# A change to a kernel

A Trainium2 kernel in raw Bass. Each change is traced through the code before it is run; then its result is given, and at the end why.

## The kernel

This version passes the check below. Lines that stand in the diff are not repeated here, as marked.

~~~python
from contextlib import ExitStack
import concourse.bass as bass
from concourse import mybir
ALU = mybir.AluOpType
ACT = mybir.ActivationFunctionType
AX = mybir.AxisListType
F32 = mybir.dt.float32
BF16 = mybir.dt.bfloat16
I32 = mybir.dt.int32
P = 128
BLOCK = 16
PER_CHUNK = 4
CHUNK = PER_CHUNK * P
LN_EPS = 1e-5
SCALE_FLOOR = 1e-12
TIE = 1.0 + 2.0 ** -21
SHIFT = 2.0 ** 22
LEAST = 1.5 * 2.0 ** 22
NEG_HIGH, NEG_LOW = -9984.0, -16.0
RSQRT_MAGIC = 1597463007.0
def layer_kernel(nc, x, wq, bq, wk, bk, wv, bv, wo, bo, w_gate, w_up, w_down, out):
    batches, seq, d = x.shape
    inner = w_gate.shape[0]
    tiles = batches * seq // P
    per_batch = seq // P
    chunks = tiles // PER_CHUNK
    k_parts = -(-inner // P)
    padded = k_parts * P
    last_part = inner - (k_parts - 1) * P
    blocks_h = inner // BLOCK
    blocks_x = CHUNK // BLOCK
    e_scale = float(d) ** -0.5
# ... lines 33 to 42 stand in the diff
        if 2 <= i <= tiles + 1:
            fills.append(("hT", i - 2))
        if 1 <= i <= tiles:
# ... lines 46 to 56 stand in the diff
        def sem(name):
            return ctx.enter_context(nc.semaphore(name))
        x_sb = sb("x_sb", [P, tiles, d])
        wq_sb, wk_sb, wv_sb, wo_sb = (sb(n, [P, d]) for n in ("wq_sb", "wk_sb", "wv_sb", "wo_sb"))
        bq_col, bk_col, bv_col, bq_scaled = (sb(n, [P, 1]) for n in ("bq_col", "bk_col", "bv_col", "bq_scaled"))
        bo_all = sb("bo_all", [P, d])
        w_raw = sb("w_raw", [P, 3, padded])
        w_norm = sb("w_norm", [P, 3, padded])
        w_magic = sb("w_magic", [P, 3, padded], BF16)
        w_q = sb("w_q", [P, 3, padded])
        w_T = sb("w_T", [P, 3, padded])
        w_stat = sb("w_stat", [P, 3, 4, padded // BLOCK])
        ident = sb("ident", [P, P])
        ident_bf = sb("ident_bf", [P, P], BF16)
        mask = sb("mask", [P, 2, P], BF16)
        stats = sb("stats", [P, tiles, 6])
        mean_var = sb("mean_var", [P, tiles, 2])
        var_eps = sb("var_eps", [P, tiles])
        rstd = sb("rstd", [P, 2, tiles])
        newton = sb("newton", [P, 2, tiles])
        xn = sb("xn", [P, tiles * d])
        xn_T = sb("xn_T", [P, tiles * P])
        x_norm = sb("x_norm", [P, tiles * d])
        x_magic = sb("x_magic", [P, tiles * d], BF16)
        x_q = sb("x_q", [P, tiles * d])
        xq_T = sb("xq_T", [P, tiles * P])
        x_stat = sb("x_stat", [P, chunks, 4, blocks_x])
        q_T = sb("q_T", [P, tiles * P])
        k_T = sb("k_T", [P, tiles * P])
        v_T = sb("v_T", [P, tiles * P])
        v_sb = sb("v_sb", [P, tiles * d])
        neg_max = sb("neg_max", [P, tiles])
        row_sum = sb("row_sum", [P, tiles])
        row_inv = sb("row_inv", [P, tiles])
# ... lines 91 to 99 stand in the diff
        h_sb = sb("h_sb", [P, 2, inner])
        h_norm = sb("h_norm", [P, 2, inner])
        h_magic = sb("h_magic", [P, 2, inner], BF16)
        h_round = sb("h_round", [P, 2, inner])
        h_q = sb("h_q", [P, 2, padded])
        h_T = sb("h_T", [P, 2, padded])
        h_stat = sb("h_stat", [P, 2, 4, blocks_h])
        scores = ctx.enter_context(nc.psum_tensor("scores", [P, seq], F32))
        gate = ctx.enter_context(nc.psum_tensor("gate", [P, 512], F32))
        up = ctx.enter_context(nc.psum_tensor("up", [P, 512], F32))
        z_ps = ctx.enter_context(nc.psum_tensor("z_ps", [P, 512], F32))
        shared = [ctx.enter_context(nc.psum_tensor(f"shared{n}", [P, 512], F32)) for n in range(3)]
        x_loaded = [sem(f"x_loaded{c}") for c in range(chunks)]
        ffn_weights_loaded = [sem(f"ffn_weights_loaded{n}") for n in range(3)]
        attn_weights_loaded = sem("attn_weights_loaded")
        bo_loaded = sem("bo_loaded")
        wo_loaded = sem("wo_loaded")
        cleared = sem("cleared")
        rows_cleared = sem("rows_cleared")
        constants_ready = sem("constants_ready")
        bank_filled = sem("bank_filled")
        bank_copied = sem("bank_copied")
        bias_scaled = sem("bias_scaled")
        stats_done = sem("stats_done")
        rstd_steps = sem("rstd_steps")
        xn_done = sem("xn_done")
        scores_done = sem("scores_done")
        max_done = sem("max_done")
        exp_done = sem("exp_done")
        sum_inverted = sem("sum_inverted")
        z_done = sem("z_done")
        z_scaled = sem("z_scaled")
        gate_up_done = sem("gate_up_done")
        tanh_done = sem("tanh_done")
        gated_done = sem("gated_done")
        h_done = sem("h_done")
        xffn_done = sem("xffn_done")
        out_done = sem("out_done")
        stored = sem("stored")
        class Quant:
            def __init__(self, kind, src, norm, magic, rounded, q, stat, factor):
                self.src, self.norm, self.magic, self.rounded, self.q, self.stat = src, norm, magic, rounded, q, stat
                self.factor = factor
                self.amax_done = sem(f"{kind}_amax_done")
                self.scales_done = sem(f"{kind}_scales_done")
                self.inverse_done = sem(f"{kind}_inverse_done")
                self.normed_done = sem(f"{kind}_normed_done")
                self.magic_done = sem(f"{kind}_magic_done")
                self.sum_done = sem(f"{kind}_sum_done")
                self.rounded_done = sem(f"{kind}_rounded_done")
                self.quantised_done = sem(f"{kind}_quantised_done")
        def by_block(ap):
            return ap.rearrange("p (b j) -> p b j", j=BLOCK)
        def spread(ap, n):
            return ap.rearrange("p (b o) -> p b o", o=1).to_broadcast([P, n, BLOCK])
        wide = [padded, padded, inner]
        w_quant = Quant("w", [w_raw[:, n, :wide[n]] for n in range(3)], [w_norm[:, n, :wide[n]] for n in range(3)],
                        [w_magic[:, n, :wide[n]] for n in range(3)], [w_norm[:, n, :wide[n]] for n in range(3)],
                        [w_q[:, n, :wide[n]] for n in range(3)],
                        [[w_stat[:, n, k, :wide[n] // BLOCK] for k in range(4)] for n in range(3)], 1.0)
        def of_chunk(t):
            return [t[:, c * CHUNK:(c + 1) * CHUNK] for c in range(chunks)]
        x_quant = Quant("x", of_chunk(xn), of_chunk(x_norm), of_chunk(x_magic), of_chunk(x_norm), of_chunk(x_q),
                        [[x_stat[:, c, k, :] for k in range(4)] for c in range(chunks)], 1.0)
        h_quant = Quant("h", [h_sb[:, i % 2, :] for i in range(tiles)], [h_norm[:, i % 2, :] for i in range(tiles)],
                        [h_magic[:, i % 2, :] for i in range(tiles)], [h_round[:, i % 2, :] for i in range(tiles)],
                        [h_q[:, i % 2, :inner] for i in range(tiles)],
                        [[h_stat[:, i % 2, k, :] for k in range(4)] for i in range(tiles)], 2.0)
        def tile_cols(t, i):
            return t[:, i * P:(i + 1) * P]
        block = ctx.enter_context(nc.Block())
        @block.sync
        def _(sp):
            for c in range(chunks):
                sp.dma_start(x_sb[:, c * PER_CHUNK:(c + 1) * PER_CHUNK, :],
                             x_rows[:, c * PER_CHUNK:(c + 1) * PER_CHUNK, :]).then_inc(x_loaded[c], 16)
                if c == 0:
                    for t, w in ((wq_sb, wq), (wk_sb, wk), (wv_sb, wv)):
                        sp.dma_start(t[:, :], w).then_inc(attn_weights_loaded, 16)
                    for t, b in ((bq_col, bq), (bk_col, bk), (bv_col, bv)):
# ... lines 180 to 188 stand in the diff
            pool.memset(w_q[:, 2, inner:padded], 0.0).then_inc(cleared, 1)
            pool.memset(h_q[:, :, inner:padded], 0.0).then_inc(cleared, 1)
            pool.memset(ident[:, :], 0.0).then_inc(cleared, 1)
            pool.memset(ident_bf[:, :], 0.0).then_inc(cleared, 1)
            pool.memset(mask[:, :, :], 0.0).then_inc(cleared, 1)
            pool.wait_ge(cleared, 5)
            for t in (ident, ident_bf):
                pool.affine_select(out=t[:, :], in_=t[:, :], compare_op=ALU.not_equal, fill=1.0, base=0,
                                   pattern=[[-1, P]], channel_multiplier=1).then_inc(constants_ready, 1)
            for n, value in enumerate((NEG_HIGH, NEG_LOW)):
                pool.affine_select(out=mask[:, n, :], in_=mask[:, n, :], compare_op=ALU.is_ge, fill=value, base=0,
                                   pattern=[[-1, P]], channel_multiplier=1).then_inc(constants_ready, 1)
            def normalise(q, j):
                pool.wait_ge(q.inverse_done, j + 1)
                if q is h_quant and j >= 2:
                    pool.wait_ge(q.rounded_done, j - 1)
                n = q.stat[j][2].shape[1]
                pool.tensor_tensor(by_block(q.norm[j]), by_block(q.src[j]), spread(q.stat[j][2], n),
                                   ALU.mult).then_inc(q.normed_done, 1)
            def dequantise(q, j):
                pool.wait_ge(q.rounded_done, j + 1)
                if q is h_quant and j >= 2:
                    pool.wait_ge(bank_filled, place[("hT", j - 2)] + 1)
                n = q.stat[j][3].shape[1]
                pool.tensor_tensor(by_block(q.q[j]), by_block(q.rounded[j]), spread(q.stat[j][3], n),
# ... lines 214 to 222 stand in the diff
            normalise(x_quant, 0)
            for n in range(3):
                dequantise(w_quant, n)
            dequantise(x_quant, 0)
            for i in range(steps):
                if 1 <= i <= tiles:
                    dequantise(h_quant, i - 1)
                if i >= 3:
# ... lines 231 to 241 stand in the diff
                whole = (k_parts - 1) * P
                act.dma_start(w_raw[:, n, 0:whole].rearrange("p (t k) -> p t k", k=d),
                              w[0:whole, :].rearrange("(t p) k -> p t k", p=P)).then_inc(ffn_weights_loaded[n], 16)
                act.dma_start(w_raw[0:last_part, n, whole:padded], w[whole:inner, :]).then_inc(ffn_weights_loaded[n], 16)
            act.dma_start(w_raw[:, 2, 0:inner], w_down).then_inc(ffn_weights_loaded[2], 16)
            def empty(key, dst, src=slice(0, CHUNK), func=ACT.Copy, **kw):
                n = place[key]
                act.wait_ge(bank_filled, n + 1)
                act.activation(dst, shared[n % 3][:, src], func, **kw).then_inc(bank_copied, 1)
            def magic(q, j):
                act.wait_ge(q.normed_done, j + 1)
# ... lines 253 to 270 stand in the diff
            for n, key in enumerate(("wgT", "wuT", "wdT")):
                empty((key, 0), w_T[:, n, :], slice(0, padded))
# ... lines 273 to 320 stand in the diff
                for c in range(first // PER_CHUNK, last // PER_CHUNK):
                    dve.wait_ge(x_loaded[c], 16)
                    for t in range(c * PER_CHUNK, (c + 1) * PER_CHUNK):
                        dve.bn_stats(stats[:, t, :], x_sb[:, t, :]).then_inc(stats_done, 1)
                for t in range(first, last):
                    dve.wait_ge(stats_done, last + first if first == 0 else 2 * first + (last - first))
                    dve.bn_aggr(mean_var[:, t, :], stats[:, t, :]).then_inc(stats_done, 1)
                dve.wait_ge(stats_done, 2 * last)
                base = 0 if first == 0 else 12
                cols = slice(first, last)
                v, half = var_eps[:, cols], newton[:, 0, cols]
                count = [base]
                def then(ins):
                    count[0] += 1
                    ins.then_inc(rstd_steps, 1)
                    dve.wait_ge(rstd_steps, count[0])
                then(dve.tensor_scalar(v, mean_var[:, cols, 1], LN_EPS, None, ALU.add))
                then(dve.tensor_scalar(half.bitcast(I32), v.bitcast(I32), 1, None, ALU.logical_shift_right))
                then(dve.tensor_scalar(rstd[:, 0, cols].bitcast(I32), half.bitcast(I32), -1.0, RSQRT_MAGIC,
                                       ALU.mult, ALU.add))
                for k in range(3):
                    y, new = rstd[:, k % 2, cols], rstd[:, (k + 1) % 2, cols]
                    then(dve.tensor_tensor(newton[:, 0, cols], y, y, ALU.mult))
                    then(dve.scalar_tensor_tensor(newton[:, 1, cols], newton[:, 0, cols], -0.5, v, ALU.mult, ALU.mult))
                    then(dve.scalar_tensor_tensor(new, newton[:, 1, cols], 1.5, y, ALU.add, ALU.mult))
            def layer_norm(c):
                for t in range(c * PER_CHUNK, (c + 1) * PER_CHUNK):
                    dve.tensor_scalar(tile_cols(xn, t), x_sb[:, t, :], mean_var[:, t, 0:1], rstd[:, 1, t:t + 1],
                                      ALU.subtract, ALU.mult).then_inc(xn_done, 1)
            def block_scales(q, j):
                amax, larger, inverse, negative = q.stat[j]
                if q is h_quant and j >= 2:
                    dve.wait_ge(q.quantised_done, j - 1)
                dve.tensor_reduce(amax, by_block(q.src[j]), AX.X, ALU.max,
                                  apply_absolute_value=True).then_inc(q.amax_done, 1)
                dve.wait_ge(q.amax_done, j + 1)
                f = q.factor
                dve.tensor_scalar(larger, amax, TIE / 6.0, TIE * SCALE_FLOOR * f, ALU.mult,
                                  ALU.max).then_inc(q.scales_done, 1)
                dve.tensor_scalar(negative, amax, -1.0 / (6.0 * f), -SCALE_FLOOR, ALU.mult,
                                  ALU.min).then_inc(q.scales_done, 1)
                dve.wait_ge(q.scales_done, 2 * j + 1)
                dve.reciprocal(inverse, larger).then_inc(q.inverse_done, 1)
            def round_to_grid(q, j):
                dve.wait_ge(q.magic_done, j + 1)
                if q is h_quant and j >= 2:
                    dve.wait_ge(q.quantised_done, j - 1)
                dve.scalar_tensor_tensor(q.rounded[j], q.magic[j], LEAST, q.norm[j], ALU.max,
                                         ALU.add).then_inc(q.sum_done, 1)
                dve.wait_ge(q.sum_done, j + 1)
                dve.scalar_tensor_tensor(q.rounded[j], q.magic[j], LEAST, q.rounded[j], ALU.max,
                                         ALU.subtract).then_inc(q.rounded_done, 1)
            dve.memset(w_raw[last_part:P, 0:2, (k_parts - 1) * P:padded], 0.0).then_inc(rows_cleared, 1)
            layer_stats(0, PER_CHUNK)
            layer_norm(0)
            dve.wait_ge(rows_cleared, 1)
            for n in range(3):
                dve.wait_ge(ffn_weights_loaded[n], 32 if n < 2 else 16)
# ... lines 379 to 410 stand in the diff
                    dve.scalar_tensor_tensor(gated[:, i % 2, :], tanh_g[:, i % 2, :], 1.0, gate[:, :inner],
                                             ALU.add, ALU.mult).then_inc(gated_done, 1)
                    dve.wait_ge(gated_done, i + 1)
                    if i >= 2:
                        dve.wait_ge(h_quant.normed_done, i - 1)
                    dve.tensor_tensor(h_sb[:, i % 2, :], up[:, :inner], gated[:, i % 2, :],
# ... lines 417 to 430 stand in the diff
                n = place[key]
                if n >= 3:
                    pe.wait_ge(bank_copied, n - 2)
                return shared[n % 3]
            def copied(key):
                pe.wait_ge(bank_copied, place[key] + 1)
            def transposes(key, src, parts):
                out_bank = bank(key)
# ... lines 439 to 512 stand in the diff
                    copied(("hT", j))
                    down_bank = bank(("down", j))
                    for k in range(k_parts):
                        rows = P if k < k_parts - 1 else last_part
                        mm = pe.matmul(down_bank[:, :d], h_T[:rows, j % 2, k * P:(k + 1) * P],
# ... lines 518 to 535 stand in the diff
    import numpy as _np
    import concourse.bacc as _bacc
    from concourse import mybir as _mybir
    from concourse.bass_utils import run_bass_kernel_spmd as _run
    nc = _bacc.Bacc("TRN2", target_bir_lowering=False, num_devices=1)
    arrays, args = {}, []
    for name in _INS:
        a = _np.ascontiguousarray(inputs[name])
        arrays[f"in_{name}_dram"] = a
        args.append(nc.dram_tensor(f"in_{name}_dram", a.shape, _mybir.dt.from_np(a.dtype), kind="ExternalInput").ap())
    x = inputs['L0_attn_x']
    args.append(nc.dram_tensor("out_0_dram", tuple(x.shape), _mybir.dt.from_np(_np.dtype('float32')),
                               kind="ExternalOutput").ap())
    layer_kernel(nc, *args)
    r = _run(nc, [arrays], core_ids=[0])
    return r.results[0]["out_0_dram"]
~~~

## The check

Each version is built for the chip and then run in the instruction-level simulator with its race detector on. The run must end, and the outputs must be finite and agree with the reference within bounds. A version can fail by a data race, a semaphore race, a deadlock, NaN or inf, wrong values, a read of memory that it has not written, or a refusal by the build. The simulator fills memory that was never written with NaN and refuses most reads of bytes that still belong to an earlier tile. The race detector takes semaphore waits and drains, with what follows from them, as order. Queue order serves between TensorE's matmuls and transposes, except in the row-tile case below; on another engine it does not order a compute instruction's write after an earlier compute instruction's read, whatever the distance. It also counts as data races, when nothing orders them, two engines on one PSUM bank and 32-partition quadrant, reads included; two matmuls from different row tiles of one tiling mode into one bank and quadrant; and two Pool instructions in which different Q7 cores both read or both write the same 16 partitions, the cores being counted from each operand's start partition. A wait on an engine's compute instruction covers its earlier compute instructions. Most reads of SBUF or PSUM bytes last written under another tensor's name are refused, padding included.

## Change 1, to the kernel above

~~~diff
--- before.py
+++ after.py
@@ -33,10 +33,21 @@
     assert d == P and seq % CHUNK == 0
     x_rows = x.rearrange("b s d -> (b s) d").rearrange("(t p) d -> p t d", p=P)
     out_rows = out.rearrange("b s d -> (b s) d").rearrange("(t p) d -> p t d", p=P)
-    fills = [("xnT", 0), ("qT", 0), ("kT", 0), ("vT", 0), ("v", 0), ("wgT", 0), ("wuT", 0), ("wdT", 0), ("xqT", 0)]
+    half = per_batch // 2
+    order = [b * per_batch + t for b in range(batches) for n in range(half)
+             for t in ((n, per_batch - 1 - n) if b == 0 else (half + n, half - 1 - n))]
     steps = tiles + 3
-    def halves(i):
-        return -(-(i % per_batch + 1) // 4)
+    ahead = seq // CHUNK
+    def keys_of(p):
+        return order[p] % per_batch + 1
+    def halves(p):
+        return -(-keys_of(p) // 4)
+    def chunk_of_step(i, first):
+        c = i // PER_CHUNK + first
+        return c if c < chunks else None
+    fills = [(k, c) for c in range(ahead) for k in ("xnT", "qT", "kT", "vT", "v")]
+    fills += [("wgT", 0), ("wuT", 0), ("wdT", 0), ("xqT", 0)]
+    qkv_of_step = {0: ("xnT",), 1: ("qT", "kT"), 2: ("vT",), 3: ("v",)}
     for i in range(steps):
         if 1 <= i <= tiles:
             fills += [(f"pT{h}", i - 1) for h in range(halves(i - 1))]
@@ -46,11 +57,13 @@
             fills.append(("yT", i - 1))
         if 2 <= i <= tiles + 1:
             fills.append(("down", i - 2))
-        if i < tiles and i % 4 == 1 and i // 4 + 1 < chunks:
-            fills += [(k, i // 4 + 1) for k in ("xnT", "qT", "kT", "vT", "v")]
-        if i < tiles and i % 4 == 3 and i // 4 + 1 < chunks:
-            fills.append(("xqT", i // 4 + 1))
+        if chunk_of_step(i, ahead) is not None:
+            fills += [(k, chunk_of_step(i, ahead)) for k in qkv_of_step[i % PER_CHUNK]]
+        if chunk_of_step(i, 1) is not None and i % PER_CHUNK == 3:
+            fills.append(("xqT", chunk_of_step(i, 1)))
     place = {key: n for n, key in enumerate(fills)}
+    outs_of_step = [[t for t in range(tiles) if max(order.index(t) + 2, t + 3) == i] for i in range(steps)]
+    out_order = [t for ts in outs_of_step for t in ts]
     with ExitStack() as ctx:
         def sb(name, shape, dt=F32):
             return ctx.enter_context(nc.sbuf_tensor(name, shape, dt))
@@ -91,9 +104,9 @@
         p_sb = sb("p_sb", [P, 2, seq])
         p_T = sb("p_T", [P, 2, seq])
         y_T = sb("y_T", [P, 2, P])
-        z_sb = sb("z_sb", [P, 2, d])
+        z_sb = sb("z_sb", [P, tiles, d])
         ffn_sb = sb("ffn_sb", [P, 2, d])
-        x_ffn = sb("x_ffn", [P, 2, d])
+        x_ffn = sb("x_ffn", [P, tiles, d])
         out_sb = sb("out_sb", [P, tiles, d])
         tanh_g = sb("tanh_g", [P, 2, inner])
         gated = sb("gated", [P, 2, inner])
@@ -180,9 +193,9 @@
                         sp.dma_start(t[:, :], b.rearrange("(p o) -> p o", o=1)).then_inc(attn_weights_loaded, 16)
                     sp.dma_start(wo_sb[:, :], wo).then_inc(wo_loaded, 16)
             sp.dma_start(bo_all[:, :], bo.rearrange("(o n) -> o n", o=1).to_broadcast([P, d])).then_inc(bo_loaded, 16)
-            for i in range(tiles):
-                sp.wait_ge(out_done, i + 1)
-                sp.dma_start(out_rows[:, i, :], out_sb[:, i, :]).then_inc(stored, 16)
+            for n, t in enumerate(out_order):
+                sp.wait_ge(out_done, n + 1)
+                sp.dma_start(out_rows[:, t, :], out_sb[:, t, :]).then_inc(stored, 16)
             sp.wait_ge(stored, 16 * tiles)
         @block.gpsimd
         def _(pool):
@@ -214,9 +227,7 @@
                                    ALU.mult).then_inc(q.quantised_done, 1)
             def add_ffn(i):
                 pool.wait_ge(bank_copied, place[("down", i)] + 1)
-                if i >= 2:
-                    pool.wait_ge(out_done, i - 1)
-                pool.tensor_tensor(x_ffn[:, i % 2, :], ffn_sb[:, i % 2, :], x_sb[:, i, :],
+                pool.tensor_tensor(x_ffn[:, i, :], ffn_sb[:, i % 2, :], x_sb[:, i, :],
                                    ALU.add).then_inc(xffn_done, 1)
             for n in range(3):
                 normalise(w_quant, n)
@@ -231,11 +242,11 @@
                     add_ffn(i - 3)
                 if i < tiles:
                     normalise(h_quant, i)
-                if i < tiles and i // 4 + 1 < chunks:
-                    if i % 4 == 0:
-                        normalise(x_quant, i // 4 + 1)
-                    if i % 4 == 2:
-                        dequantise(x_quant, i // 4 + 1)
+                c = chunk_of_step(i, 1)
+                if c is not None and i % PER_CHUNK == 0:
+                    normalise(x_quant, c)
+                if c is not None and i % PER_CHUNK == 2:
+                    dequantise(x_quant, c)
         @block.scalar
         def _(act):
             for n, w in enumerate((w_gate, w_up)):
@@ -253,18 +264,24 @@
                 if q is h_quant and j >= 2:
                     act.wait_ge(q.rounded_done, j - 1)
                 act.activation(q.magic[j], q.norm[j], ACT.Abs, scale=SHIFT).then_inc(q.magic_done, 1)
-            def chunk_qkv(c):
+            def empty_qkv(kind, c):
                 cols = slice(c * CHUNK, (c + 1) * CHUNK)
-                empty(("xnT", c), xn_T[:, cols])
-                if c == 0:
-                    act.wait_ge(attn_weights_loaded, 16 * 6)
-                    act.activation(bq_scaled[:, :], bq_col[:, :], ACT.Copy, scale=e_scale).then_inc(bias_scaled, 1)
-                    act.wait_ge(bias_scaled, 1)
-                empty(("qT", c), q_T[:, cols], func=ACT.Relu, bias=bq_scaled[:, :], scale=e_scale)
-                empty(("kT", c), k_T[:, cols], func=ACT.Relu, bias=bk_col[:, :])
-                empty(("vT", c), v_T[:, cols], func=ACT.Relu, bias=bv_col[:, :])
-                empty(("v", c), v_sb[:, cols])
-            chunk_qkv(0)
+                if kind == "xnT":
+                    empty(("xnT", c), xn_T[:, cols])
+                if kind == "qT":
+                    empty(("qT", c), q_T[:, cols], func=ACT.Relu, bias=bq_scaled[:, :], scale=e_scale)
+                if kind == "kT":
+                    empty(("kT", c), k_T[:, cols], func=ACT.Relu, bias=bk_col[:, :])
+                if kind == "vT":
+                    empty(("vT", c), v_T[:, cols], func=ACT.Relu, bias=bv_col[:, :])
+                if kind == "v":
+                    empty(("v", c), v_sb[:, cols])
+            act.wait_ge(attn_weights_loaded, 16 * 6)
+            act.activation(bq_scaled[:, :], bq_col[:, :], ACT.Copy, scale=e_scale).then_inc(bias_scaled, 1)
+            act.wait_ge(bias_scaled, 1)
+            for c in range(ahead):
+                for kind in ("xnT", "qT", "kT", "vT", "v"):
+                    empty_qkv(kind, c)
             for n in range(3):
                 magic(w_quant, n)
             magic(x_quant, 0)
@@ -273,48 +290,48 @@
             empty(("xqT", 0), xq_T[:, 0:CHUNK])
             for i in range(steps):
                 if 1 <= i <= tiles:
+                    p = i - 1
+                    if p >= 2:
+                        act.wait_ge(bank_filled, place[("yT", p - 2)] + 1)
+                    for h in range(halves(p)):
+                        width = min(keys_of(p) * P - h * 512, 512)
+                        empty((f"pT{h}", p), p_T[:, p % 2, h * 512:h * 512 + width], slice(0, width))
                     magic(h_quant, i - 1)
                 if i < tiles:
-                    nk = i % per_batch + 1
+                    width = keys_of(i) * P
                     act.wait_ge(max_done, i + 1)
                     if i >= 2:
                         act.wait_ge(bank_filled, place[(f"pT{halves(i - 2) - 1}", i - 2)] + 1)
-                    act.activation(p_sb[:, i % 2, :nk * P], scores[:, :nk * P], ACT.Exp, bias=neg_max[:, i:i + 1],
+                    act.activation(p_sb[:, i % 2, :width], scores[:, :width], ACT.Exp, bias=neg_max[:, i:i + 1],
                                    scale=1.0, accum_out=row_sum[:, i:i + 1]).then_inc(exp_done, 1)
                     act.wait_ge(gate_up_done, i + 1)
                     if i >= 2:
                         act.wait_ge(gated_done, i - 1)
                     act.activation(tanh_g[:, i % 2, :], gate[:, :inner], ACT.Tanh, scale=0.5).then_inc(tanh_done, 1)
-                if 1 <= i <= tiles:
-                    j = i - 1
-                    nk = j % per_batch + 1
-                    if j >= 2:
-                        act.wait_ge(bank_filled, place[("yT", j - 2)] + 1)
-                    for h in range(halves(j)):
-                        width = min(nk * P - h * 512, 512)
-                        empty((f"pT{h}", j), p_T[:, j % 2, h * 512:h * 512 + width], slice(0, width))
                 if 2 <= i <= tiles + 1:
                     j = i - 2
                     if j >= 2:
                         act.wait_ge(bank_filled, place[("down", j - 2)] + 1)
                     empty(("hT", j), h_T[:, j % 2, :], slice(0, padded))
                 if 1 <= i <= tiles:
-                    j = i - 1
-                    if j >= 2:
-                        act.wait_ge(z_done, j - 1)
-                    empty(("yT", j), y_T[:, j % 2, :], slice(0, P))
+                    p = i - 1
+                    if p >= 2:
+                        act.wait_ge(z_done, p - 1)
+                    empty(("yT", p), y_T[:, p % 2, :], slice(0, P))
                 if 2 <= i <= tiles + 1:
                     j = i - 2
                     if j >= 2:
                         act.wait_ge(xffn_done, j - 1)
                     empty(("down", j), ffn_sb[:, j % 2, :], slice(0, P))
-                if i < tiles and i // 4 + 1 < chunks:
-                    if i % 4 == 1:
-                        magic(x_quant, i // 4 + 1)
-                        chunk_qkv(i // 4 + 1)
-                    if i % 4 == 3:
-                        c = i // 4 + 1
-                        empty(("xqT", c), xq_T[:, c * CHUNK:(c + 1) * CHUNK])
+                c = chunk_of_step(i, ahead)
+                if c is not None:
+                    for kind in qkv_of_step[i % PER_CHUNK]:
+                        empty_qkv(kind, c)
+                c = chunk_of_step(i, 1)
+                if c is not None and i % PER_CHUNK == 1:
+                    magic(x_quant, c)
+                if c is not None and i % PER_CHUNK == 3:
+                    empty(("xqT", c), xq_T[:, c * CHUNK:(c + 1) * CHUNK])
         @block.vector
         def _(dve):
             def layer_stats(first, last):
@@ -379,32 +396,33 @@
                 block_scales(w_quant, n)
             dve.wait_ge(xn_done, PER_CHUNK)
             block_scales(x_quant, 0)
+            layer_stats(PER_CHUNK, tiles)
+            layer_norm(1)
             for n in range(3):
                 round_to_grid(w_quant, n)
             round_to_grid(x_quant, 0)
-            layer_stats(PER_CHUNK, tiles)
+            for c in range(ahead, chunks):
+                layer_norm(c)
             for i in range(steps):
+                if 2 <= i <= tiles + 1:
+                    p = i - 2
+                    dve.reciprocal(row_inv[:, p:p + 1], row_sum[:, p:p + 1]).then_inc(sum_inverted, 1)
+                    dve.wait_ge(sum_inverted, p + 1)
+                    dve.wait_ge(z_done, p + 1)
+                    if p == 0:
+                        dve.wait_ge(bo_loaded, 16)
+                    dve.scalar_tensor_tensor(z_sb[:, order[p], :], z_ps[:, :d], row_inv[:, p:p + 1], bo_all[:, :],
+                                             ALU.mult, ALU.add).then_inc(z_scaled, 1)
                 if i < tiles:
-                    nk = i % per_batch + 1
                     dve.wait_ge(scores_done, i + 1)
-                    dve.tensor_reduce(neg_max[:, i:i + 1], scores[:, :nk * P], AX.X, ALU.max,
+                    dve.tensor_reduce(neg_max[:, i:i + 1], scores[:, :keys_of(i) * P], AX.X, ALU.max,
                                       negate=True).then_inc(max_done, 1)
                 if 1 <= i <= tiles:
                     round_to_grid(h_quant, i - 1)
-                if 2 <= i <= tiles + 1:
-                    j = i - 2
-                    dve.reciprocal(row_inv[:, j:j + 1], row_sum[:, j:j + 1]).then_inc(sum_inverted, 1)
-                    dve.wait_ge(sum_inverted, j + 1)
-                    dve.wait_ge(z_done, j + 1)
-                    if j == 0:
-                        dve.wait_ge(bo_loaded, 16)
-                    dve.scalar_tensor_tensor(z_sb[:, j % 2, :], z_ps[:, :d], row_inv[:, j:j + 1], bo_all[:, :],
-                                             ALU.mult, ALU.add).then_inc(z_scaled, 1)
-                if i >= 3:
-                    j = i - 3
-                    dve.wait_ge(z_scaled, j + 1)
-                    dve.wait_ge(xffn_done, j + 1)
-                    dve.scalar_tensor_tensor(out_sb[:, j, :], z_sb[:, j % 2, :], 0.0, x_ffn[:, j % 2, :],
+                for t in outs_of_step[i]:
+                    dve.wait_ge(z_scaled, order.index(t) + 1)
+                    dve.wait_ge(xffn_done, t + 1)
+                    dve.scalar_tensor_tensor(out_sb[:, t, :], z_sb[:, t, :], 0.0, x_ffn[:, t, :],
                                              ALU.max, ALU.add).then_inc(out_done, 1)
                 if i < tiles:
                     dve.wait_ge(tanh_done, i + 1)
@@ -417,14 +435,11 @@
                                       ALU.mult).then_inc(h_done, 1)
                     dve.wait_ge(h_done, i + 1)
                     block_scales(h_quant, i)
-                if i < tiles and i // 4 + 1 < chunks:
-                    c = i // 4 + 1
-                    if i % 4 == 0:
-                        layer_norm(c)
-                        dve.wait_ge(xn_done, (c + 1) * PER_CHUNK)
-                        block_scales(x_quant, c)
-                    if i % 4 == 2:
-                        round_to_grid(x_quant, c)
+                c = chunk_of_step(i, 1)
+                if c is not None and i % PER_CHUNK == 0:
+                    block_scales(x_quant, c)
+                if c is not None and i % PER_CHUNK == 2:
+                    round_to_grid(x_quant, c)
         @block.tensor
         def _(pe):
             def bank(key):
@@ -439,74 +454,72 @@
                 for k in range(parts):
                     last = pe.transpose(out_bank[:, k * P:(k + 1) * P], src[:, k * P:(k + 1) * P], ident[:, :])
                 last.then_inc(bank_filled, 1)
-            def chunk_qkv(c):
+            def fill_qkv(kind, c):
                 cols = slice(c * CHUNK, (c + 1) * CHUNK)
-                pe.wait_ge(xn_done, (c + 1) * PER_CHUNK)
-                transposes(("xnT", c), xn[:, cols], PER_CHUNK)
-                if c == 0:
-                    pe.wait_ge(attn_weights_loaded, 16 * 6)
-                copied(("xnT", c))
-                for key, w in (("qT", wq_sb), ("kT", wk_sb), ("vT", wv_sb)):
-                    pe.matmul(bank((key, c))[:, :], w[:, :], xn_T[:, cols], start=True,
+                if kind == "xnT":
+                    pe.wait_ge(xn_done, (c + 1) * PER_CHUNK)
+                    transposes(("xnT", c), xn[:, cols], PER_CHUNK)
+                elif kind == "v":
+                    copied(("vT", c))
+                    transposes(("v", c), v_T[:, cols], PER_CHUNK)
+                else:
+                    if kind == "qT" and c == 0:
+                        pe.wait_ge(attn_weights_loaded, 16 * 6)
+                    if kind == "qT":
+                        copied(("xnT", c))
+                    w = {"qT": wq_sb, "kT": wk_sb, "vT": wv_sb}[kind]
+                    pe.matmul(bank((kind, c))[:, :], w[:, :], xn_T[:, cols], start=True,
                               stop=True).then_inc(bank_filled, 1)
-                copied(("vT", c))
-                transposes(("v", c), v_T[:, cols], PER_CHUNK)
-            def chunk_xq(c):
+            def fill_xq(c):
                 pe.wait_ge(x_quant.quantised_done, c + 1)
                 transposes(("xqT", c), x_q[:, c * CHUNK:(c + 1) * CHUNK], PER_CHUNK)
-            def tile_scores(i):
-                b, nk = i // per_batch, i % per_batch + 1
-                if i % per_batch % 4 == 0:
-                    copied(("kT", i // PER_CHUNK))
-                if i >= 1:
-                    pe.wait_ge(exp_done, i)
-                for h in range(halves(i)):
-                    width = min(nk * P - h * 512, 512)
-                    pe.matmul(scores[:, h * 512:h * 512 + width], tile_cols(q_T, i),
-                              k_T[:, b * seq + h * 512:b * seq + h * 512 + width], start=True,
-                              stop=(h < halves(i) - 1))
-                diagonal = scores[:, (nk - 1) * P:nk * P]
-                pe.matmul(diagonal, ident_bf[:, :], mask[:, 0, :], start=False, stop=False)
-                pe.matmul(diagonal, ident_bf[:, :], mask[:, 1, :], start=False, stop=True).then_inc(scores_done, 1)
-            def gate_up(i):
-                if i == 0:
-                    copied(("wuT", 0))
-                copied(("xqT", i // PER_CHUNK))
-                if i >= 1:
-                    pe.wait_ge(h_done, i)
-                pe.matmul(gate[:, :inner], tile_cols(xq_T, i), w_T[:, 0, :inner], start=True, stop=True)
-                pe.matmul(up[:, :inner], tile_cols(xq_T, i), w_T[:, 1, :inner], start=True,
-                          stop=True).then_inc(gate_up_done, 1)
             pe.wait_ge(constants_ready, 4)
-            chunk_qkv(0)
+            for c in range(ahead):
+                for kind in ("xnT", "qT", "kT", "vT", "v"):
+                    fill_qkv(kind, c)
             for n, key in enumerate(("wgT", "wuT", "wdT")):
                 pe.wait_ge(w_quant.quantised_done, n + 1)
                 transposes((key, 0), w_q[:, n, :], k_parts)
-            chunk_xq(0)
+            fill_xq(0)
             for i in range(steps):
+                if 1 <= i <= tiles:
+                    p = i - 1
+                    pe.wait_ge(exp_done, p + 1)
+                    for h in range(halves(p)):
+                        transposes((f"pT{h}", p), p_sb[:, p % 2, h * 512:(h + 1) * 512], min(keys_of(p) - 4 * h, 4))
                 if i < tiles:
-                    tile_scores(i)
-                    gate_up(i)
-                if 1 <= i <= tiles:
-                    j = i - 1
-                    nk = j % per_batch + 1
-                    pe.wait_ge(exp_done, j + 1)
-                    for h in range(halves(j)):
-                        transposes((f"pT{h}", j), p_sb[:, j % 2, h * 512:(h + 1) * 512], min(nk - 4 * h, 4))
+                    t, width = order[i], keys_of(i) * P
+                    copied(("kT", t // PER_CHUNK))
+                    if i >= 1:
+                        pe.wait_ge(exp_done, i)
+                    for h in range(halves(i)):
+                        end = min(width, (h + 1) * 512)
+                        first_key = t // per_batch * seq
+                        pe.matmul(scores[:, h * 512:end], tile_cols(q_T, t),
+                                  k_T[:, first_key + h * 512:first_key + end], start=True,
+                                  stop=(h < halves(i) - 1))
+                    diagonal = scores[:, width - P:width]
+                    pe.matmul(diagonal, ident_bf[:, :], mask[:, 0, :], start=False, stop=False)
+                    pe.matmul(diagonal, ident_bf[:, :], mask[:, 1, :], start=False, stop=True).then_inc(scores_done, 1)
+                    copied(("wdT", 0))
+                    copied(("xqT", i // PER_CHUNK))
+                    if i >= 1:
+                        pe.wait_ge(h_done, i)
+                    pe.matmul(gate[:, :inner], tile_cols(xq_T, i), w_T[:, 0, :inner], start=True, stop=True)
+                    pe.matmul(up[:, :inner], tile_cols(xq_T, i), w_T[:, 1, :inner], start=True,
+                              stop=True).then_inc(gate_up_done, 1)
                 if 2 <= i <= tiles + 1:
                     j = i - 2
                     pe.wait_ge(h_quant.quantised_done, j + 1)
                     transposes(("hT", j), h_q[:, j % 2, :], k_parts)
                 if 1 <= i <= tiles:
-                    j = i - 1
-                    b, nk = j // per_batch, j % per_batch + 1
-                    copied((f"pT{halves(j) - 1}", j))
-                    if j % per_batch % 4 == 0:
-                        copied(("v", j // PER_CHUNK))
-                    y_bank = bank(("yT", j))
-                    for k in range(nk):
-                        mm = pe.matmul(y_bank[:, :P], tile_cols(v_sb, b * per_batch + k),
-                                       p_T[:, j % 2, k * P:(k + 1) * P], start=(k == 0), stop=(k == nk - 1))
+                    p = i - 1
+                    copied((f"pT{halves(p) - 1}", p))
+                    copied(("v", order[p] // PER_CHUNK))
+                    y_bank = bank(("yT", p))
+                    for k in range(keys_of(p)):
+                        mm = pe.matmul(y_bank[:, :P], tile_cols(v_sb, order[p] // per_batch * per_batch + k),
+                                       p_T[:, p % 2, k * P:(k + 1) * P], start=(k == 0), stop=(k == keys_of(p) - 1))
                     mm.then_inc(bank_filled, 1)
                 if 2 <= i <= tiles + 1:
                     j = i - 2
@@ -518,18 +531,20 @@
                                        w_T[:rows, 2, k * P:(k + 1) * P], start=(k == 0), stop=(k == k_parts - 1))
                     mm.then_inc(bank_filled, 1)
                 if 1 <= i <= tiles:
-                    j = i - 1
-                    copied(("yT", j))
-                    if j == 0:
+                    p = i - 1
+                    copied(("yT", p))
+                    if p == 0:
                         pe.wait_ge(wo_loaded, 16)
-                    if j >= 1:
-                        pe.wait_ge(z_scaled, j)
-                    pe.matmul(z_ps[:, :d], y_T[:, j % 2, :], wo_sb[:, :], start=True, stop=True).then_inc(z_done, 1)
-                if i < tiles and i // 4 + 1 < chunks:
-                    if i % 4 == 1:
-                        chunk_qkv(i // 4 + 1)
-                    if i % 4 == 3:
-                        chunk_xq(i // 4 + 1)
+                    if p >= 1:
+                        pe.wait_ge(z_scaled, p)
+                    pe.matmul(z_ps[:, :d], y_T[:, p % 2, :], wo_sb[:, :], start=True, stop=True).then_inc(z_done, 1)
+                c = chunk_of_step(i, ahead)
+                if c is not None:
+                    for kind in qkv_of_step[i % PER_CHUNK]:
+                        fill_qkv(kind, c)
+                c = chunk_of_step(i, 1)
+                if c is not None and i % PER_CHUNK == 3:
+                    fill_xq(c)
 _INS = ['L0_attn_x', 'L0_attn_Wq', 'L0_attn_bq', 'L0_attn_Wk', 'L0_attn_bk', 'L0_attn_Wv', 'L0_attn_bv',
         'L0_attn_Wo', 'L0_attn_bo', 'L0_ffn_w_gate', 'L0_ffn_w_up', 'L0_ffn_w_down']
 def kernel(**inputs):
~~~

### Trace

**Step 1. The hunks in order.**
- Fill list: new `order`, `keys_of(p)`, `halves(p)`, `chunk_of_step`, `ahead`, and `qkv_of_step`; `fills` and `place` reordered; new `outs_of_step`, `out_order`.
- SBUF: `z_sb` and `x_ffn` grow from 2 to `tiles` slots.
- SP: stores follow `out_order`, on `out_done`.
- Pool: `add_ffn` loses its `out_done` wait; x quantisation is guarded by `chunk_of_step(i, 1)`.
- ACT: `empty_qkv` by kind; the bias scaling moves first; `pT` copies move to the top of the step; `p` indexes positions.
- DVE: second `layer_stats` and `layer_norm(1)` move before the w rounding; remaining norms precede the loop; z scaling moves to the top; outs are taken by list; the `xn_done` wait before `block_scales(x_quant, c)` goes.
- PE: `fill_qkv` by kind; `pT` transposes precede scores; q, k and v tiles are indexed through `order`.

**Step 2. Shapes.** Scores with `halves` up to 2 take two PSUM banks, and gate, up, z and three shared banks bring the total to eight. That indicates seq 1024, so `per_batch` = 8 and `ahead` = 2. Batches are not printed; take 2, giving tiles 16, chunks 4, steps 19. With seq 512, `layer_norm(1)` would be repeated by `range(ahead, chunks)`; the two-half score code speaks for 1024.

**Step 3. Is `order` a permutation?** Batch 0 gives 0,7,1,6,2,5,3,4. Batch 1 gives 12,11,13,10,14,9,15,8. Each tile appears once. Keys are 1,8,2,7,3,6,4,5,5,4,6,3,7,2,8,1.

**Step 4. Do PE, ACT and `fills` agree?** In a step, `fills` has pT, hT, yT, down, qkv kinds, xqT. PE writes pT, (scores), hT, yT, down, (z), qkv, xq. ACT empties pT, (exp, tanh), hT, yT, down, qkv, xqT. The prologue is five kinds for c = 0, 1, then wgT, wuT, wdT, xqT, identical on both. Chunk 2 fills occur in steps 0..3, chunk 3 in steps 4..7; xqT 1, 2, 3 in steps 3, 7, 11. At i = 15 `chunk_of_step` returns None. Ring use stays consistent: fill n waits `bank_copied` n-2, which covers fill n-3.

**Step 5. Are q, k and v ready for the new order?** Position 1 is tile 7 and needs chunk 1, copied in the prologue; `copied(("kT", 1))` also covers qT 1 and chunk 0. Position 8 is tile 12: it waits kT 3, filled in step 5, and later v 3, filled in step 7. Both precede step 8 on PE, so no wait is for a later fill. Position 9, tile 11, waits chunk 2. The last, tile 8, needs one key tile, chunk 2.

**Step 6. Score arithmetic.** For p = 1, width is 1024: h = 0 writes 0:512, h = 1 writes 512:1024, and the diagonal is 896:1024. For p = 8, keys 5: 0:512 and 512:640, diagonal 512:640, `first_key` 1024. The diagonal always lies in the last half, whose `start=True` cleared that bank and wrote those columns, so the mask adds, as the Trainium skill's PSUM page describes. The pT transposes for keys 5 take 4 and 1 parts, and ACT copies 512 and 128 columns. y uses `order[p] // 8 * 8 + k`, the right batch.

**Step 7. Removed `xn_done` wait: does DVE read stale xn?** The Vector engine page warns that the automatic DRAIN after every DVE op does not make a same-engine read-after-write safe. `layer_norm(1)` is followed by `round_to_grid(w_quant, 0)`, which waits `sum_done` of a later DVE instruction; that covers earlier ones. `layer_norm(2)` and (3) precede the loop, where `dve.wait_ge(h_done, i + 1)` in step 0 comes before any `block_scales(x_quant, ...)`. The read is ordered. The counts stay in chunk order, so PE's waits for 8, 12 and 16 mean what they say.

**Step 8. Second statistics pass.** For (4, 16), `stats_done` is 8 before; 12 bn_stats make 20 = 2*4+12; then 32. `rstd_steps` base 12 matches 3 + 9 increments earlier. It waits only on x loads and itself. PE's xnT 1 waits for it, while ACT has not begun `magic(w_quant)`; DVE needs magic only afterward. No cycle.

**Step 9. Is `row_sum` ordered before the early reciprocal?** Position p is read at step p+2. DVE waited `tanh_done` p+1 in step p, and that tanh follows exp p on ACT, so the wait covers it. `row_inv` is waited through `sum_inverted`; z_ps through `z_done` p+1. PE overwrites z_ps at position p only after `z_scaled` p. For p = 15, `tanh_done` 16 was waited in step 15.

**Step 10. Do the moved blocks form a cycle?** Middle step i = 8: DVE first waits `z_done` 7, PE step 7, which needs `z_scaled` 6 from DVE step 7 and the yT copy from ACT step 7. PE then waits exp 8 (ACT step 7), transposes pT, waits `h_done` 8 (DVE step 7), and issues gate/up. ACT copies pT 7, waits normed 8 from Pool step 7, and exp 8 after DVE's max. DVE round 7 needs magic 7, already possible. Outs then need `add_ffn(5)` at most, whose down copy belongs to ACT step 7; Pool's preceding dequantise needs round 7, issued before the outs. Everything points backward. Steps 0 and 16..18 only drop work.

**Step 11. Reuse of two-slot buffers.** p_sb: exp p waits the last pT fill of p-2. p_T: waits yT p-2. y_T: waits `z_done` p-1, covering position p-2. ffn_sb: waits `xffn_done` j-1, covering add j-2. scores: PE waits `exp_done` i, and exp itself followed the max read. gate and up: `h_done` i follows tanh and both reads. Each overwrite has a wait.

**Step 12. Outputs.** Tile t leaves at max(index+2, t+3): t = 7 at step 10, t = 8 at 17, t = 15 at 18. The greatest is 18, within steps. `z_sb` and `x_ffn` have one slot per tile, so the dropped `out_done` wait guarded nothing that remains. `z_scaled` index+1 and `xffn_done` t+1 are both issued by then. SP's nth wait matches DVE's nth out.

**Step 13. Biases and space.** ACT waits all six attention loads, scales bq and waits `bias_scaled` before its first use. Growth is 14 × 512 × 2 = 14 KiB. `inner` is not printed, but padded is at most 512; with 384 the sum is roughly 176 KiB against about 208, and 512 adds under 15 KiB.

**Step 14. Weighing.** No open fault remains. The riskiest new access is DVE's read of xn without its own wait, closed by `dve.wait_ge(q.sum_done, j + 1)` and `dve.wait_ge(h_done, i + 1)`. Residual risk lies in the unprinted shapes and hidden lines. The forecast is a pass.

Verdict before the run: it passes the check (chance of passing: 88 in 100).

### Result

The version passed the check.

## Why change 1 passed

A near version deadlocked:

~~~text
DeadlockException: Deadlock detected!
simulate(): machine quiescent with 14 timeline(s) still parked — deadlock:
  Core 0: DVE waits for PL, PL waits for DVE.
  Core 0: DVE is stuck at I-923 (TensorScalarPtr, kernel.py:423): xffn_done (Sem129) is 0 and must be >= 1. PL I-152 (TensorTensor, kernel.py:230) would add 1, but comes 2 instructions after I-149, where PL is stuck; 15 more instructions would add to it.
  Core 0: PL is stuck at I-149 (EventSemaphore, just before kernel.py:226): h_rounded_done (Sem154) is 2 and must be >= 3. DVE I-928 (TensorScalarPtr, kernel.py:388) would add 1, but comes 3 instructions after I-923, where DVE is stuck; 13 more instructions would add to it.
[cut]
~~~

From that version to this one:

~~~diff
--- before.py
+++ after.py
@@ -418,4 +418,6 @@
                     dve.tensor_reduce(neg_max[:, i:i + 1], scores[:, :keys_of(i) * P], AX.X, ALU.max,
                                       negate=True).then_inc(max_done, 1)
+                if 1 <= i <= tiles:
+                    round_to_grid(h_quant, i - 1)
                 for t in outs_of_step[i]:
                     dve.wait_ge(z_scaled, order.index(t) + 1)
@@ -423,6 +425,4 @@
                     dve.scalar_tensor_tensor(out_sb[:, t, :], z_sb[:, t, :], 0.0, x_ffn[:, t, :],
                                              ALU.max, ALU.add).then_inc(out_done, 1)
-                if 1 <= i <= tiles:
-                    round_to_grid(h_quant, i - 1)
                 if i < tiles:
                     dve.wait_ge(tanh_done, i + 1)
~~~

The easiest place to break was the DVE–Pool exchange in each step. Pool issues `dequantise(h_quant, i - 1)` before `add_ffn(i - 3)`, and the former starts with `pool.wait_ge(q.rounded_done, j + 1)`. DVE's outputs wait `dve.wait_ge(xffn_done, t + 1)`. DVE must therefore issue `round_to_grid(h_quant, i - 1)` before the `outs_of_step[i]` loop, as this version does.

The near version put the loop first. The first output is tile 0, at step max(0 + 2, 0 + 3) = 3. DVE stops at I-923 with `xffn_done` 0, needing 1. Pool I-152, `add_ffn(0)`, would add it, but Pool stands at I-149, before `dequantise(h_quant, 2)`, with `h_rounded_done` 2, needing 3. DVE I-928, the rounding for tile 2, would add that, but it sits behind I-923. Each engine issues in order, so neither moves. With the rounding first, its own waits lead to Pool and ACT work that does not depend on this step's outputs: `magic_done` needs `normed_done` from Pool's previous step, and `quantised_done` at j - 1 is older still.

The deciding rule is in-order issue with semaphore waits. The code shows the cycle and the message confirms it.

On a chip. No chip run of this version is shown, and a pass in the simulator leaves that open.

The trace in hindsight. The forecast was right. Step 10 decided it: for i = 8 it notes outputs needing `add_ffn(5)`, and that Pool's preceding dequantise "needs round 7, issued before the outs". That is exactly the order the near version reversed. Step 14 ranks the DVE read of `xn` as riskiest instead; the near run shows a thinner margin at the Pool exchange.

Recounted: the permutation, the steps 10, 17 and 18 of step 12, counts 20 and 32, and 14 KiB growth.

Step 2 takes two batches as a guess, and seq 1024 is inferred from bank count; step 13 rests on the unprinted `inner`. The pass settles the doubt about space and cycles for the checked shapes, not the shapes themselves.

To carry over. When outputs are reordered against other work on one engine, follow each wait to the producing engine and check what that engine waits for earlier in its own queue: where the increment which frees it comes from the reordered engine itself, it must be issued before the new wait.
